# A change to a kernel

A Trainium2 kernel in raw Bass. Each change is traced through the code before it is run; then its result is given, and at the end why.

## The inputs

The reference program's inputs, by name, type and shape:

~~~text
x: float32 [1250, 512]
src: int32 [20000]
dst: int32 [20000]
edge_attr_8: float32 [20000, 8]
edge_type_2: int32 [20000]
edge_weight: float32 [20000]
L0_gnn_weight: float32 [512, 512]
L0_gnn_bias: float32 [512]
L1_gnn_basis1: float32 [30, 512, 512]
L1_gnn_att1: float32 [2, 30]
L1_gnn_gate_w1: float32 [2, 512, 1]
L1_gnn_root1: float32 [512, 512]
L1_gnn_bias1: float32 [512]
L1_gnn_basis2: float32 [30, 512, 512]
L1_gnn_att2: float32 [2, 30]
L1_gnn_gate_w2: float32 [2, 512, 1]
L1_gnn_root2: float32 [512, 512]
L1_gnn_bias2: float32 [512]
L2_gnn_W: float32 [512, 512]
L2_gnn_b: float32 [512]
L3_gnn_Wq: float32 [512, 512]
L3_gnn_bq: float32 [512]
L3_gnn_Wk: float32 [512, 512]
L3_gnn_bk: float32 [512]
L3_gnn_Wv: float32 [512, 512]
L3_gnn_bv: float32 [512]
L3_gnn_Wo: float32 [512, 512]
L3_gnn_bo: float32 [512]
~~~

## The kernel

This version passes the check below. Parts that the changes do not touch are left out, as marked.

~~~python
from contextlib import ExitStack
import concourse.bass as bass
from concourse import mybir
F32 = mybir.dt.float32
F16 = mybir.dt.float16
BF16 = mybir.dt.bfloat16
I32 = mybir.dt.int32
ALU = mybir.AluOpType
ACT = mybir.ActivationFunctionType
AX = mybir.AxisListType
P = 128
NODES = 1250
NT = -(-NODES // P)
NN = NT * P
D = 512
FT = D // P
EDGES = 20000
EC = 125
CH = EDGES // EC
HALF = CH // 2
HEADS = 8
DK = D // HEADS
BASES = 30
BJ = BASES * FT
RELS = 2
EPS = 1e-5
ROWB = 320
NROWB = NN // ROWB
CW = 10
TT = NN // CW
MA = 4
MB = CW * HEADS
MH = MB + CW * MA
PIECES = [(0, 512), (512, 1024), (1024, NN)]
HOTS = 8
BIG = 1e30
MSCALE = 64.0
LAST = NODES - (NT - 1) * P
def gnn_resnorm(nc, a, out):
    ctx = ExitStack()
    with ctx:
        def sb(name, shape, dt):
            return ctx.enter_context(nc.sbuf_tensor(name, shape, dt))
        def sem(name):
            return ctx.enter_context(nc.semaphore(name))
        def dram(name, shape, dt):
            return nc.dram_tensor(name, shape, dt, kind="Internal").ap()
        adj_d = dram("adj_d", (NN * MA, NN), F32)
        bias_d = dram("bias_d", (NN * HEADS, NN), F32)
        w_d = [dram(f"w_d{i}", (RELS * FT, P, D), F32) for i in range(2)]
# ... lines 51 to 55 left out
        XX = sb("XX", [P, NT * D + FT * NN], F32)
        X = XX[:, 0:NT * D].rearrange("p (k f) -> p k f", k=NT)
        XT = XX[:, NT * D:].rearrange("p (f n) -> p f n", f=FT)
        R1 = sb("R1", [P, 2 * NT * NN], F16)
        R2 = sb("R2", [P, NT * NN], F32)
        R3 = sb("R3", [P, RELS * FT * NN], F32)
        W = sb("W", [P, 3, FT, D], F32)
        ident = sb("ident", [P, P], F32)
        ident16 = sb("ident16", [P, P], F16)
        ones = sb("ones", [P, P], F32)
        brow = sb("brow", [1, D], F32)
        stat = sb("stat", [P, 16], F32)
        gw = sb("gw", [P, 2, FT, RELS], F32)
        gate = sb("gate", [P, NT, RELS], F32)
        dis = sb("dis", [P, NT], F32)
        degs = sb("degs", [P, NT], F32)
        dis16 = sb("dis16", [P, 2, NT], F16)
# ... lines 73 to 75 left out
        w_b = W[:, :, :, :].rearrange("p a b c -> p (a b c)")
        r1 = R1[:, :]
        r2 = R2[:, :]
        r3 = R3[:, :]
# ... lines 80 to 112 left out
        def tmp(n):
            nonlocal o
            o += n
            assert o <= 6 * NN
            return r3[:, o - n:o]
# ... lines 118 to 149 left out
        CT = R1[:, :].rearrange("p (r k n) -> p r k n", r=2, k=NT)
        A0 = R2[:, :].rearrange("p (k n) -> p k n", k=NT)
        GX = r2[:, 0:NT * D * RELS].bitcast(F16).rearrange("p (r q k f) -> p r q k f", r=RELS, q=2, k=NT)
        XR = r2[:, 0:NT * D].rearrange("p (k f) -> p k f", k=NT)
        YT = R3[:, :].rearrange("p (r f n) -> p r f n", r=RELS, f=FT)
        trow = r2[0:1, NT * D * RELS:NT * D * RELS + NN]
        LNT = r2[:, NT * D * RELS + NN:NT * D * RELS + NN + 2 * D].rearrange("p (s f) -> p s f", s=2)
        SUP = R3[:, 0:NT * D].rearrange("p (k f) -> p k f", k=NT)
# ... lines 158 to 163 left out
        def halves(region, slot, n):
            return region[0:n, slot * HEADS * NN // 2:(slot + 1) * HEADS * NN // 2].bitcast(F16).rearrange(
                "p (h n) -> p h n", h=HEADS)
        QHH = halves(r2, 0, P)
        QL = halves(r2, 1, DK + 1)
        KHL = halves(r3, 0, P)
        KH = halves(r3, 1, DK + 1)
        r1f = R1[:, :].bitcast(F32)
        VA = r1f[:, NT * NN // 2:NT * NN // 2 + NT * HEADS * (DK + 1)].rearrange(
# ... lines 173 to 180 left out
        yT = XT
        HB = 2 * ROWB
        ER = r1f[:, 0:2 * HB].rearrange("p (s n) -> p s n", s=2)
        BR = r1f[:, 2 * HB:6 * HB].rearrange("p (s n) -> p s n", s=4)
# ... lines 185 to 187 left out
        PS = ctx.enter_context(nc.psum_tensor("PS", [P, 8, 512], F32))
        def mm_out(b, n, m=P):
            return PS[0:m, b, 0:n]
# ... lines 191 to 210 left out
        ct_made = sem("ct_made")
        a0_made = sem("a0_made")
        wgt_in = sem("wgt_in")
        x_in = [sem(f"x_in{i}") for i in range(4)]
        agg_done = sem("agg_done")
        agg_free = sem("agg_free")
        z_done = sem("z_done")
        x_made = sem("x_made")
        bias_in = sem("bias_in")
        xt_done = sem("xt_done")
        xt_made = sem("xt_made")
        gate_done = sem("gate_done")
        gate_made = sem("gate_made")
        hi_made = sem("hi_made")
        lo_made = sem("lo_made")
# ... lines 226 to 229 left out
        q_done = sem("q_done")
        qkh_made = sem("qkh_made")
        qkl_made = sem("qkl_made")
        qk_copied = sem("qk_copied")
        v_made = sem("v_made")
        mt_done = sem("mt_done")
        mask_made = sem("mask_made")
        s_done = sem("s_done")
# ... lines 238 to 270 left out
        def within(v, least, most):
            return nc.s_assert_within(v, least, most,
                                      skip_runtime_bounds_check_because="made on the chip from chunk numbers")
        def tile_ranges(eng, t4):
            ap = tab[:, bass.ds(t4 * 4, 4)]
            _, vals = nc.values_load_multi_w_load_instructions(ap, engines=(eng.engine,), min_val=0,
                                                                max_val=2 ** 31 - 1)
            ranges = []
            for p in vals:
                first = within((p >> 8) & 255, 0, CH - 2)
                end = within(first + (p & 255), 2, CH)
                ranges.append((first, end, eng.snap(p >> 16)))
            return ranges
        def flat(ap):
            return ap.rearrange("p a b -> p (a b)")
        RELS_OF = [1, 2, 2, 1]
        GROUPS = [0] + [FT * r for r in RELS_OF[1:]]
        AGG0 = [NROWB * sum(GROUPS[:s]) for s in range(5)]
        PARTS0 = [NT * sum(RELS_OF[1:s]) for s in range(4)]
        NORMS = {0: 0, 2: 1, 3: 2, 4: 3}
        @block.sync
        def _(sp):
# ... lines 293 to 308 left out
            def load_basis(layer, step, h):
                src = a[f"basis{layer + 1}"].rearrange("b (j t) n -> (b j) t n", j=FT)
                sp.dma_start(basis[0:BJ, h, :, :], src[:, bass.ds(step * 4, 4), :]).then_inc(basis_in[h], 16)
# ... lines 312 to 326 left out
            def matrices_in(k, first, slot):
                sp.dma_start(adjin[:, slot, :, :], adj_d.rearrange("(n m) r -> n m r", m=MA)[
                    bass.ds(k * P, P), first:first + 2, :]).then_inc(adj_in[slot], 16)
            for layer in range(2):
# ... lines 331 to 338 left out
                else:
                    for j in range(4):
                        sp.wait_ge(stored[j], 32 * 17)
                    with sp.Fori(0, NT // 2) as k:
                        for q in range(3):
                            group(1, k * 3 + (16 + q), k * 3 + q, True)
                        sp.wait_ge(ct_made, k * RELS + 1)
                        matrices_in(k, 0, 0)
                    group(1, 31, 15, False)
# ... lines 348 to 350 left out
                    x_in[k // 3], 16)
            sp.wait_ge(x_pad, 1)
            sp.dma_start(X[0:LAST, NT - 1, :], a["x"][(NT - 1) * P:NODES, :]).then_inc(x_in[3], 16)
            def load_w(slot, src):
                sp.dma_start(W[:, slot, :, :], src.rearrange("(t p) n -> p t n", p=P)).then_inc(wgt_in, 16)
            def load_b(name):
                sp.dma_start(brow[:, :], a[name].rearrange("(u n) -> u n", u=1)).then_inc(bias_in, 16)
            load_w(0, a["W0"])
            load_b("b0")
            for j in range(4):
                sp.wait_ge(stored[j], 32 * 33)
# ... lines 362 to 370 left out
            for i in range(2):
                sp.wait_ge(z_done, NT * (i + 1))
                sp.wait_ge(x_made, NT * (i + 1))
                if i == 0:
                    sp.dma_start(x1_d, X[:, :, :].rearrange("p k f -> p (k f)")).then_inc(x1_out, 16)
                for r in range(RELS):
                    sp.dma_start(W[:, r, :, :], w_d[i][FT * r:FT * (r + 1), :, :].rearrange("t p n -> p t n")).then_inc(
                        wgt_in, 16)
                load_w(2, a[f"root{i + 1}"])
                load_b(f"bias{i + 1}")
            sp.wait_ge(agg_done, AGG0[3])
            sp.wait_ge(x1_out, 16)
            sp.dma_start(XR.rearrange("p k f -> p (k f)"), x1_d).then_inc(x1_in, 16)
            sp.wait_ge(z_done, NT * 3)
            load_w(0, a["W2"])
            load_b("b2")
            sp.wait_ge(z_done, NT * 4)
            load_w(0, a["Wq"])
            load_w(1, a["Wk"])
            load_w(2, a["Wv"])
            load_b("bv")
            for o_ in range(FT):
                hs = slice(2 * o_, 2 * o_ + 2)
                sp.wait_ge(qkh_made, 6 * o_ + 6)
                sp.dma_start(QHH[DK:P, hs, :], QHH[0:DK, hs, :]).then_inc(qk_copied, 16)
                sp.dma_start(KH[0:DK, hs, :], KHL[0:DK, hs, :]).then_inc(qk_copied, 16)
            sp.wait_ge(mx_made, 1)
            sp.dma_start(max_d, mxT[0:NT * HEADS, :]).then_inc(mxd, 16)
            sp.wait_ge(mxd, 16)
            sp.dma_start(QL[DK:DK + 1, :, :].rearrange("p h (k n) -> p h k n", n=P),
                         max_d.rearrange("(u k h) n -> u h k n", u=1, h=HEADS)).then_inc(mrow_in, 16)
            load_w(0, a["Wo"])
            sp.wait_ge(v_made, NT)
            load_b("bo")
            def store_den(rb, h):
                g = rb * HEADS + h
                sp.wait_ge(y_made, g * 2 + 6)
                sp.dma_start(den_d[h:h + 1, bass.ds(rb * HB, HB)], den[:, h % 2, :]).then_inc(den_out[h % 2], 16)
            def on_partitions(m, rb, h):
                return m[h:h + 1, bass.ds(rb * HB, HB)].rearrange("u (p n) -> (u p) n", p=P)
            def load_den(rb, h):
                sp.wait_ge(den_out[h % 2], rb * (8 * HEADS) + 16 * (h // 2 + 2))
                sp.dma_start(denp, on_partitions(den_d, rb, h)).then_inc(den_in, 16)
            def store_rden(rb, h):
                sp.wait_ge(rden_made, rb * HEADS + (h + 1))
                sp.dma_start(on_partitions(rden_d, rb, h), denp).then_inc(rden_out, 16)
            def spread_rden(rb, h):
                sp.wait_ge(rden_out, rb * (16 * HEADS) + 16 * (h + 1))
                sp.wait_ge(yn_made, rb * HEADS + (h + 1))
                sp.dma_start(rden[DK * (h % 2):DK * (h % 2 + 1), :],
                             rden_d[h:h + 1, bass.ds(rb * HB, HB)].broadcast_to([DK, HB])).then_inc(rden_in[h % 2], 16)
# ... lines 422 to 441 left out
        def _(pool):
# ... lines 443 to 457 left out
            pool.affine_select(out=upper, in_=upper, compare_op=ALU.is_ge, fill=0.0,
                               base=0, pattern=[[1, TT]], channel_multiplier=-1).then_inc(const, 1)
            pool.wait_ge(ready, 3)
            pool.tensor_tensor(ownH[0:EC, :, MB:MH].rearrange("p c (w m) -> p c w m", m=MA),
                               eq[0:EC, :, :].rearrange("p c (w u) -> p c w u", u=1).broadcast_to([EC, CH, CW, MA]),
                               valA[0:EC, :, :].rearrange("p c (u m) -> p c u m", u=1).broadcast_to([EC, CH, CW, MA]),
                               ALU.mult).then_inc(owna_made, 1)
            pool.wait_ge(a_built, 1)
            pool.memset(X[:, NT - 1, :], 0.0).then_inc(x_pad, 1)
            pool.wait_ge(z_done, 4 * NT)
            pool.memset(KH[DK:DK + 1, :, :], MSCALE).then_inc(pool_made, 1)
            pool.wait_ge(pool_made, 1)
            pool.memset(VA[:, :, :, DK:DK + 1], 1.0).then_inc(pool_made, 1)
            pool.sem_inc(yn_made, 2)
            with pool.Fori(0, 2) as rb:
                for h in range(HEADS):
                    rows, cols = slice(DK * (h % 2), DK * (h % 2 + 1)), bass.ds(rb * HB, HB)
                    d, y = rden[rows, :], yT[rows, h // 2, cols]
                    pool.wait_ge(rden_in[h % 2], rb * (8 * HEADS) + 16 * (h // 2 + 1))
                    pool.wait_ge(y_made, rb * (2 * HEADS) + (2 * h + 6))
                    pool.tensor_tensor(y, y, d, ALU.mult).then_inc(yn_made, 1)
        CONST = 12
        EDGE_LOADS = 12
        @block.vector
        def _(dve):
            V = nc.vector
            chain = [0]
            def step(ins):
                chain[0] += 1
                ins.then_inc(vs, 1)
                dve.wait_ge(vs, chain[0])
# ... lines 489 to 515 left out
                                 iota16[0:EC, 0:CW].rearrange("p (u w) -> p u w", u=1).broadcast_to([EC, CH, CW]),
                                 ALU.is_equal))
            V.tensor_copy(rowf[0:EC, 0:1], rowf[0:EC, 0:1]).then_inc(ready, 1)
            V.tensor_scalar(valA[0:EC, :, 0], typ_i[0:EC, :], 0, None, ALU.is_equal)
            V.tensor_scalar(valA[0:EC, :, 1], typ_i[0:EC, :], 0, None, ALU.not_equal)
            step(V.tensor_copy(valA[0:EC, :, 2], wgt[0:EC, :]))
            V.tensor_tensor(valA[0:EC, :, 3], wgt[0:EC, :], valA[0:EC, :, 2], ALU.subtract)
# ... lines 523 to 576 left out
            def make(rng, t4, j):
                lo, hi, off = rng
                with dve.Fori(lo, hi) as c:
                    v = c + off
                    dve.wait_ge(hot_used, v + 1)
                    V.tensor_scalar(flat(hot[0:EC, bass.ds(v & (HOTS - 1), 1), :]), iota16[0:EC, :],
                                    base[0:EC, bass.ds(t4, 1), j], key[0:EC, bass.ds(c, 1)], ALU.add,
                                    ALU.is_equal).then_inc(hot_made, 1)
# ... lines 585 to 593 left out
            def norm(s, i):
                dve.wait_ge(z_done, s * NT + i + 1)
                z = mm_out(4 + i % 2, D)
                r = (LNT if s else LNT0)[:, i % 2, :]
                if s == 3:
                    step(V.scalar_tensor_tensor(r, z, dis[:, i:i + 1], X[:, i, :], ALU.mult, ALU.add))
                elif s == 2:
                    step(V.tensor_tensor(r, z, XR[:, i, :], ALU.add))
                else:
                    step(V.tensor_tensor(r, z, X[:, i, :], ALU.add))
                step(V.bn_stats(bns, r))
                V.bn_aggr(mv, bns).then_inc(var_made, 1)
                dve.wait_ge(std_made, NORMS[s] * NT + i + 1)
                step(V.reciprocal(rstd, std))
                V.tensor_scalar(X[:, i, :], r, mv[:, 0:1], rstd, ALU.subtract, ALU.mult).then_inc(x_made, 1)
                dve.wait_ge(x_made, s * NT + i + 1)
            def low_parts(done, rels, scale):
                for r in range(rels):
                    for k in range(NT):
                        done += 1
                        dve.wait_ge(hi_made, done)
                        V.scalar_tensor_tensor(GX[:, r, 1, k, :], X[:, k, :], scale(k, r), GX[:, r, 0, k, :],
                                               ALU.mult, ALU.subtract).then_inc(lo_made, 1)
            for i in range(NT):
                norm(0, i)
            for layer in range(2):
                dve.wait_ge(gate_made, layer + 1)
                low_parts(layer * NT * RELS, RELS, lambda k, r: gate[:, k, r:r + 1])
            dve.wait_ge(agg_done, AGG0[3])
            ct = R1[:, :]
            step(V.tensor_tensor(ct[:, 0:NT * NN], ct[:, 0:NT * NN], ct[:, NT * NN:], ALU.add))
            step(V.tensor_copy(ct[:, NT * NN:], ct[:, 0:NT * NN]))
# ... lines 626 to 632 left out
            dve.wait_ge(deg_done, 1)
            V.tensor_copy(degs[:, :], mm_out(0, NT)).then_inc(deg_copied, 1)
            dve.wait_ge(dis_made, 1)
            step(V.reciprocal(dis[:, :], dis[:, :]))
            step(V.tensor_copy(dis16[:, 0, :], dis[:, :]))
            V.tensor_tensor(dis16[:, 1, :], dis[:, :], dis16[:, 0, :], ALU.subtract).then_inc(s2, 1)
            low_parts(2 * NT * RELS, 1, lambda k, r: dis[:, k:k + 1])
            for i in range(NT):
                norm(3, i)
            for g in range(2 * FT * 3):
                o_, which, p_ = g // 6, g // 3 % 2, g % 3
                lo, hi = PIECES[p_]
# ... lines 645 to 670 left out
            def reciprocals(rb, h):
                dve.wait_ge(den_in, rb * (16 * HEADS) + 16 * (h + 1))
                V.tensor_scalar(denp, denp, 1e-30, None, ALU.max).then_inc(den_made, 1)
                dve.wait_ge(den_made, rb * HEADS + (h + 1))
                V.reciprocal(denp, denp).then_inc(rden_made, 1)
# ... lines 676 to 688 left out
        def _(act):
            S = nc.scalar
# ... lines 691 to 700 left out
            def group(t4):
                rngs = tile_ranges(act, t4)
                for j in range(4):
                    lo, hi, off = rngs[j]
                    act.wait_ge(hot_used, hi + off + HOTS)
                    act.wait_ge(stored[j], t4 * 32 + 32)
                    S.activation(stage[0:MH, j, :], PS[0:MH, 3 * (j % 2):3 * (j % 2) + 3, :].rearrange(
                        "p a b -> p (a b)")[:, 0:NN], ACT.Copy).then_inc(staged[j], 1)
                    if j % 2:
                        act.wait_ge(w_done, t4 * 2 + (j // 2 + 1))
                        act.wait_ge(w_stored, t4 * 64 + 16)
                        S.activation(wst[:, j // 2, :], PS[:, 6 + j // 2, :], ACT.Copy).then_inc(w_copied, 1)
            def counts(k, slot, n):
                act.wait_ge(adj_in[slot], n)
                for r in range(RELS):
                    S.activation(flat(CT[:, r, bass.ds(k, 1), :]), adjin[:, slot, r, :], ACT.Copy).then_inc(
                        ct_made, 1)
# ... lines 718 to 727 left out
            def deviation(s, i):
                act.wait_ge(var_made, NORMS[s] * NT + i + 1)
                S.activation(std, mv[:, 1:2], ACT.Sqrt, bias=eps).then_inc(std_made, 1)
            def normed_and_turned(s, n):
                for i in range(NT + 1):
                    if i < NT:
                        deviation(s, i)
                    if i >= 1:
                        transposed(n, i - 1)
                    if s == 0 and i % 2 and i < NT:
                        m = NT + i // 2
                        counts(m - NT // 2, m % 2, 16 * (m // 2 + 1 + (NT // 2 if m % 2 == 0 else 0)))
            def aggregated(s):
                with act.Fori(0, NROWB) as rb:
                    for g in range(GROUPS[s]):
                        act.wait_ge(agg_done, rb * GROUPS[s] + (AGG0[s] + g + 1))
                        S.activation(YT[:, g // FT, g % FT, bass.ds(rb * ROWB, ROWB)], PS[:, g % 4, 0:ROWB],
                                     ACT.Copy).then_inc(agg_free, 1)
                    if s == 3:
                        act.wait_ge(deg_done, rb + 2)
                        S.activation(trow[:, bass.ds(rb * ROWB, ROWB)], PS[0:1, 4, 0:ROWB], ACT.Copy).then_inc(
                            t_made, 1)
            def transposed(n, i):
                act.wait_ge(xt_done, n + i + 1)
                S.activation(XT[:, :, i * P:(i + 1) * P], PS[:, 6 + i % 2, :].rearrange("p (a b) -> p a b", a=FT),
                             ACT.Copy).then_inc(xt_made, 1)
            def high_parts(rels, scale):
                for r in range(rels):
                    for k in range(NT):
                        S.activation(GX[:, r, 0, k, :], X[:, k, :], ACT.Copy, scale=scale(k, r)).then_inc(hi_made, 1)
            for i in range(NT + 2):
                if i < NT:
                    transposed(0, i)
                if i >= 2:
                    act.wait_ge(sup_done, i - 1)
                    S.activation(SUP[:, i - 2, :], mm_out(i % 4, D), ACT.Copy).then_inc(sup_made, 1)
            normed_and_turned(0, NT)
            for layer in range(2):
                act.wait_ge(gate_done, NT * (layer + 1))
                S.activation(gate[:, :, :].rearrange("p a b -> p (a b)"), mm_out(0, NT * RELS), ACT.Sigmoid).then_inc(
                    gate_made, 1)
                act.wait_ge(gate_made, layer + 1)
# ... lines 770 to 790 left out
            for g in range(2 * FT * 3):
                o_, which, p_ = g // 6, g // 3 % 2, g % 3
                lo, hi = PIECES[p_]
                act.wait_ge(q_done, g + 1)
                for e in range(2):
                    h = 2 * o_ + e
                    ins = S.activation((QHH, KHL)[which][0:DK, h, lo:hi], PS[DK * e:DK * (e + 1), g % 4, 0:hi - lo],
                                       ACT.Identity, bias=qkb[:, which, h:h + 1])
                ins.then_inc(qkh_made, 1)
            for i in range(NT):
                act.wait_ge(q_done, 2 * FT * 3 + i + 1)
                S.activation(VA[:, i, :, 0:DK], mm_out(4 + i % 2, D).rearrange("p (h e) -> p h e", h=HEADS),
                             ACT.Copy).then_inc(v_made, 1)
            act.sem_inc(e_made, 2)
            act.sem_inc(y_made, 4)
            for i in range(2):
                act.sem_inc(den_out[i], 16)
            act.wait_ge(mxk_made, 1)
            def head_out(rb, h):
                g = rb * HEADS + h
                act.wait_ge(pv_done, g * NT + (NT + 4))
                b0 = 4 + 2 * (h % 2)
                S.activation(yT[DK * (h % 2):DK * (h % 2 + 1), h // 2, bass.ds(rb * HB, HB)].rearrange(
                    "p (a b) -> p a b", a=2), PS[0:DK, b0:b0 + 2, 0:ROWB], ACT.Copy).then_inc(y_made, 1)
                act.wait_ge(den_out[h % 2], rb * (8 * HEADS) + 16 * (h // 2 + 1))
                S.activation(den[:, h % 2, :].rearrange("p (a b) -> p a b", a=2), PS[DK:DK + 1, b0:b0 + 2, 0:ROWB],
                             ACT.Copy).then_inc(y_made, 1)
# ... lines 818 to 832 left out
        def _(pe):
            T = nc.tensor
# ... lines 835 to 852 left out
                def visit(c, first):
                    v = c + off
                    pe.wait_ge(hot_made, v + 1)
                    for q, part in enumerate((ownH, ownL)):
                        for b, (p0, p1) in enumerate(PIECES):
                            ins = T.matmul(mm_out(3 * (j % 2) + b, p1 - p0, (MH, MB)[q]),
                                           flat(part[0:EC, bass.ds(c, 1), :]),
                                           flat(hot[0:EC, bass.ds(v & (HOTS - 1), 1), p0:p1]),
                                           start=first and q == 0, stop=True, skip_group_check=True)
                    ins.then_inc(hot_used, 1)
# ... lines 863 to 865 left out
            def mix(layer, h, n):
                pe.wait_ge(basis_in[h], n * 16 + 16)
                pe.wait_ge(w_copied, n * 2 + 1)
                for c in range(4):
                    ins = T.matmul(PS[32 * c:32 * c + RELS * FT, 6 + h, :],
                                   attbd[0:BJ, layer, :, :].rearrange("p r j -> p (r j)"),
                                   basis[0:BJ, h, c, :], start=True, stop=True, skip_group_check=True)
                ins.then_inc(w_done, 1)
# ... lines 874 to 883 left out
            def aggregate(s):
                with pe.Fori(0, NROWB) as rb:
                    cols = bass.ds(rb * ROWB, ROWB)
                    if s == 3:
                        pe.wait_ge(t_made, rb + 1)
                    for g in range(GROUPS[s]):
                        r, f = divmod(g, FT)
                        pe.wait_ge(agg_free, rb * GROUPS[s] + (AGG0[s] + g + 1))
                        fs = slice(f * P, (f + 1) * P)
                        for k in range(NT):
                            rel = r if s < 3 else 1
                            if f == 0:
                                pe.wait_ge(hi_made, PARTS0[s] + r * NT + k + 1)
                                pe.wait_ge(lo_made, PARTS0[s] + r * NT + k + 1)
                            for q in range(2):
                                ins = T.matmul(mm_out(g % 4, ROWB), GX[:, r, q, k, fs], CT[:, rel, k, cols],
                                               start=k == 0 and q == 0, stop=k == NT - 1 and q == 1)
                        ins.then_inc(agg_done, 1)
                    if s == 3:
                        for k in range(NT):
                            for q in range(2):
                                ins = T.matmul(PS[0:1, 4, 0:ROWB], dis16[:, q, k:k + 1], CT[:, 1, k, cols],
                                               start=k == 0 and q == 0, stop=k == NT - 1 and q == 1)
                        ins.then_inc(deg_done, 1)
            def project(s, i):
                if s == 4 or i >= 2:
                    pe.wait_ge(x_made, max(s * NT, s * NT + i - 1))
                rows = slice(i * P, (i + 1) * P)
                terms = []
                if s == 0:
                    terms = [(A0[:, k, rows], SUP[:, k, :]) for k in range(NT)]
                elif s == 4:
                    terms = [(yT[:, f, rows], W[:, 0, f, :]) for f in range(FT)]
                else:
                    for r in range(RELS_OF[s]):
                        terms += [(YT[:, r, f, rows], W[:, r, f, :]) for f in range(FT)]
                    if s in (1, 2):
                        terms += [(XT[:, f, rows], W[:, 2, f, :]) for f in range(FT)]
                terms.append((trow[:, rows] if s == 3 else ones[0:1, :], brow[:, :]))
                for n, (lhs, rhs) in enumerate(terms):
                    ins = T.matmul(mm_out(4 + i % 2, D), lhs, rhs, start=n == 0, stop=n == len(terms) - 1)
                ins.then_inc(z_done, 1)
            def turn(s, n, i):
                if s >= 0:
                    pe.wait_ge(x_made, s * NT + i + 1)
                if n + i >= 2:
                    pe.wait_ge(xt_made, n + i - 1)
                for f in range(FT):
                    ins = T.transpose(PS[:, 6 + i % 2, f * P:(f + 1) * P], X[:, i, f * P:(f + 1) * P], ident[:, :])
                ins.then_inc(xt_done, 1)
            def gates(layer, i):
                pe.wait_ge(xt_made, NT * (layer + 1) + i + 1)
                for f in range(FT):
                    ins = T.matmul(PS[:, 0, RELS * i:RELS * (i + 1)], XT[:, f, i * P:(i + 1) * P],
                                   gw[:, layer, f, :], start=f == 0, stop=f == FT - 1)
                ins.then_inc(gate_done, 1)
            pe.sem_inc(agg_free, 4)
            for j in (2, 3):
# ... lines 942 to 961 left out
            for i in range(NT + 3):
# ... lines 963 to 966 left out
                if i >= 3:
                    gates(0, i - 3)
            pe.wait_ge(ct_made, NT * RELS + 1)
            for layer in range(2):
                pe.wait_ge(gate_made, layer + 1)
                aggregate(1 + layer)
                pe.wait_ge(wgt_in, 16 * (1 + 3 * (layer + 1)))
                pe.wait_ge(bias_in, 16 * (layer + 2))
                pe.wait_ge(agg_free, AGG0[layer + 2] + 4)
                for i in range(NT + 3):
                    if i < NT:
# ... lines 978 to 987 left out
            ins.then_inc(deg_done, 1)
            pe.wait_ge(s2, 1)
            aggregate(3)
            pe.wait_ge(wgt_in, 16 * 8)
            pe.wait_ge(bias_in, 16 * 4)
            pe.wait_ge(agg_free, AGG0[4] + 4)
            pe.wait_ge(t_made, NROWB + 1)
            for i in range(NT + 2):
                if i < NT:
                    project(3, i)
                if i >= 2:
                    turn(3, 3 * NT, i - 2)
            pe.wait_ge(xt_made, 4 * NT)
            pe.wait_ge(wgt_in, 16 * 11)
            pe.wait_ge(bias_in, 16 * 5)
            for g in range(2 * FT * 3):
                o_, which, p_ = g // 6, g // 3 % 2, g % 3
                lo, hi = PIECES[p_]
                if g >= 4:
                    pe.wait_ge(qkl_made, g - 3)
                for f in range(FT):
                    ins = T.matmul(mm_out(g % 4, hi - lo), W[:, which, f, o_ * P:(o_ + 1) * P], XT[:, f, lo:hi],
                                   start=f == 0, stop=f == FT - 1)
                ins.then_inc(q_done, 1)
            for i in range(NT):
                if i >= 2:
                    pe.wait_ge(v_made, i - 1)
                for f in range(FT):
                    T.matmul(mm_out(4 + i % 2, D), XT[:, f, i * P:(i + 1) * P], W[:, 2, f, :], start=f == 0,
                             stop=False)
                T.matmul(mm_out(4 + i % 2, D), ones[0:1, :], brow[:, :], start=False, stop=True).then_inc(q_done, 1)
            pe.wait_ge(v_made, NT)
            pe.wait_ge(qkl_made, 2 * FT * 3)
            pe.wait_ge(qk_copied, 32 * FT)
            turned = PS[:, 6:8, :].rearrange("p a b -> p (a b)").bitcast(F16)
            for i in range(NT):
                if i >= 1:
                    pe.wait_ge(s_used, (i - 1) * HEADS + 1)
                for k in range(NT):
                    ins = T.transpose(turned[:, k * P:(k + 1) * P], CT[:, 0, k, i * P:(i + 1) * P], ident16[:, :])
                ins.then_inc(mt_done, 1)
                for h in range(HEADS):
# ... lines 1030 to 1033 left out
                        ins = T.matmul(mm_out(3 * (idx % 2) + b, hi - lo), QHH[:, h, i * P:(i + 1) * P],
                                       KHL[:, h, lo:hi], start=True, stop=True)
                    ins.then_inc(s_done, 1)
            pe.wait_ge(mxk_made, 1)
            T.transpose(mm_out(0, P, NT * HEADS), mxk, ident[:, :]).then_inc(mxt_done, 1)
            pe.sem_inc(pv_done, 4)
            pe.wait_ge(mrow_in, 16)
            pe.wait_ge(pool_made, 2)
            pe.wait_ge(mx_made, 1)
            def scores(rb, n):
                h, j = divmod(n, NT)
                pe.wait_ge(e_made, rb * (HEADS * NT) + (n + 1))
                for k, (key, query) in enumerate(((KHL, QHH), (KH, QL))):
                    for b in range(2):
                        ins = T.matmul(mm_out(2 * (n % 2) + b, ROWB), key[:, h, j * P:(j + 1) * P],
                                       query[:, h, bass.ds(rb * HB + b * ROWB, ROWB)], start=k == 0, stop=k == 1)
                ins.then_inc(st_done, 1)
# ... lines 1051 to 1062 left out
                                       BR[:, n % 4, b * ROWB:(b + 1) * ROWB], start=j == 0, stop=j == NT - 1)
                    ins.then_inc(pv_done, 1)
            pe.wait_ge(yn_made, 2 * HEADS + 2)
            pe.wait_ge(wgt_in, 16 * 12)
            pe.wait_ge(bias_in, 16 * 6)
            for i in range(NT):
                project(4, i)
def kernel(**inputs):
# ... lines 1071 to 1101 left out
    for name, v in laid.items():
        arrays[f"in_{name}"] = np.ascontiguousarray(v)
        aps[name] = nc.dram_tensor(f"in_{name}", v.shape, mybir.dt.from_np(v.dtype), kind="ExternalInput").ap()
    out = nc.dram_tensor("out", (NODES, D), F32, kind="ExternalOutput").ap()
# ... lines 1106 to 1109 left out
~~~

## The check

Each version is built for the chip and then run in the instruction-level simulator with its race detector on. The run must end, and the outputs must be finite and agree with the reference within bounds. A version can fail by a data race, a semaphore race, a deadlock, NaN or inf, wrong values, a read of memory that it has not written, or a refusal by the build. The simulator fills memory that was never written with NaN and refuses most reads of bytes that still belong to an earlier tile.

## Change 1, to the kernel above

~~~diff
--- before.py
+++ after.py
@@ -66,6 +66,7 @@
         brow = sb("brow", [1, D], F32)
         stat = sb("stat", [P, 16], F32)
         gw = sb("gw", [P, 2, FT, RELS], F32)
+        gw16 = sb("gw16", [P, 2, 2, FT, RELS], F16)
         gate = sb("gate", [P, NT, RELS], F32)
         dis = sb("dis", [P, NT], F32)
         degs = sb("degs", [P, NT], F32)
@@ -151,7 +152,15 @@
         A0 = R2[:, :].rearrange("p (k n) -> p k n", k=NT)
         GX = r2[:, 0:NT * D * RELS].bitcast(F16).rearrange("p (r q k f) -> p r q k f", r=RELS, q=2, k=NT)
         XR = r2[:, 0:NT * D].rearrange("p (k f) -> p k f", k=NT)
-        YT = R3[:, :].rearrange("p (r f n) -> p r f n", r=RELS, f=FT)
+        YT = r3.bitcast(F16).rearrange("p (r q f n) -> p r q f n", r=RELS, q=2, f=FT)
+        XT16 = XX[:, NT * D:].bitcast(F16).rearrange("p (q f n) -> p q f n", q=2, f=FT)
+        W16 = w_b.bitcast(F16).rearrange("p (s q f n) -> p s q f n", s=3, q=2, f=FT)
+        def whole(region, at):
+            return region[:, at:at + FT * D].rearrange("p (f n) -> p f n", f=FT)
+        w_early = whole(r2, 2 * NT * D)
+        HALVED = [(w_early, 0), (w_early, 1), (w_early, 2)] * 2 + [
+            (whole(r2, NT * D), 0), (whole(r2, NT * D + FT * D), 1), (whole(r3, 4 * NN), 2),
+            (whole(r3, 8 * NN - FT * D), 0)]
         trow = r2[0:1, NT * D * RELS:NT * D * RELS + NN]
         LNT = r2[:, NT * D * RELS + NN:NT * D * RELS + NN + 2 * D].rearrange("p (s f) -> p s f", s=2)
         SUP = R3[:, 0:NT * D].rearrange("p (k f) -> p k f", k=NT)
@@ -219,6 +228,10 @@
         bias_in = sem("bias_in")
         xt_done = sem("xt_done")
         xt_made = sem("xt_made")
+        xth_made = sem("xth_made")
+        yth_made = sem("yth_made")
+        w16h_made = sem("w16h_made")
+        w16_made = sem("w16_made")
         gate_done = sem("gate_done")
         gate_made = sem("gate_made")
         hi_made = sem("hi_made")
@@ -231,6 +244,7 @@
         qkh_made = sem("qkh_made")
         qkl_made = sem("qkl_made")
         qk_copied = sem("qk_copied")
+        v_done = sem("v_done")
         v_made = sem("v_made")
         mt_done = sem("mt_done")
         mask_made = sem("mask_made")
@@ -286,6 +300,7 @@
         RELS_OF = [1, 2, 2, 1]
         GROUPS = [0] + [FT * r for r in RELS_OF[1:]]
         AGG0 = [NROWB * sum(GROUPS[:s]) for s in range(5)]
+        THREE = [(0, 0), (1, 0), (0, 1)]
         PARTS0 = [NT * sum(RELS_OF[1:s]) for s in range(4)]
         NORMS = {0: 0, 2: 1, 3: 2, 4: 3}
         @block.sync
@@ -351,11 +366,11 @@
                     x_in[k // 3], 16)
             sp.wait_ge(x_pad, 1)
             sp.dma_start(X[0:LAST, NT - 1, :], a["x"][(NT - 1) * P:NODES, :]).then_inc(x_in[3], 16)
-            def load_w(slot, src):
-                sp.dma_start(W[:, slot, :, :], src.rearrange("(t p) n -> p t n", p=P)).then_inc(wgt_in, 16)
+            def load_whole(dst, src):
+                sp.dma_start(dst, src.rearrange("(t p) n -> p t n", p=P)).then_inc(wgt_in, 16)
             def load_b(name):
                 sp.dma_start(brow[:, :], a[name].rearrange("(u n) -> u n", u=1)).then_inc(bias_in, 16)
-            load_w(0, a["W0"])
+            load_whole(W[:, 0, :, :], a["W0"])
             load_b("b0")
             for j in range(4):
                 sp.wait_ge(stored[j], 32 * 33)
@@ -374,21 +389,23 @@
                 if i == 0:
                     sp.dma_start(x1_d, X[:, :, :].rearrange("p k f -> p (k f)")).then_inc(x1_out, 16)
                 for r in range(RELS):
-                    sp.dma_start(W[:, r, :, :], w_d[i][FT * r:FT * (r + 1), :, :].rearrange("t p n -> p t n")).then_inc(
+                    if 3 * i + r:
+                        sp.wait_ge(w16_made, 3 * i + r)
+                    sp.dma_start(w_early, w_d[i][FT * r:FT * (r + 1), :, :].rearrange("t p n -> p t n")).then_inc(
                         wgt_in, 16)
-                load_w(2, a[f"root{i + 1}"])
+                sp.wait_ge(w16_made, 3 * i + 2)
+                load_whole(w_early, a[f"root{i + 1}"])
                 load_b(f"bias{i + 1}")
             sp.wait_ge(agg_done, AGG0[3])
             sp.wait_ge(x1_out, 16)
             sp.dma_start(XR.rearrange("p k f -> p (k f)"), x1_d).then_inc(x1_in, 16)
             sp.wait_ge(z_done, NT * 3)
-            load_w(0, a["W2"])
+            for n, name in enumerate(("W2", "Wq", "Wk", "Wv")):
+                load_whole(HALVED[6 + n][0], a[name])
             load_b("b2")
             sp.wait_ge(z_done, NT * 4)
-            load_w(0, a["Wq"])
-            load_w(1, a["Wk"])
-            load_w(2, a["Wv"])
             load_b("bv")
+            sp.wait_ge(w16_made, len(HALVED))
             for o_ in range(FT):
                 hs = slice(2 * o_, 2 * o_ + 2)
                 sp.wait_ge(qkh_made, 6 * o_ + 6)
@@ -399,8 +416,8 @@
             sp.wait_ge(mxd, 16)
             sp.dma_start(QL[DK:DK + 1, :, :].rearrange("p h (k n) -> p h k n", n=P),
                          max_d.rearrange("(u k h) n -> u h k n", u=1, h=HEADS)).then_inc(mrow_in, 16)
-            load_w(0, a["Wo"])
-            sp.wait_ge(v_made, NT)
+            load_whole(W[:, 1, :, :], a["Wo"])
+            sp.wait_ge(v_made, 2 * NT)
             load_b("bo")
             def store_den(rb, h):
                 g = rb * HEADS + h
@@ -464,6 +481,15 @@
                                ALU.mult).then_inc(owna_made, 1)
             pool.wait_ge(a_built, 1)
             pool.memset(X[:, NT - 1, :], 0.0).then_inc(x_pad, 1)
+            for n, (src, slot) in enumerate(HALVED):
+                pool.wait_ge(wgt_in, 16 * (n + 2))
+                if n == len(HALVED) - 1:
+                    pool.wait_ge(z_done, 4 * NT)
+                pool.tensor_copy(W16[:, slot, 0, :, :], src).then_inc(w16h_made, 1)
+                pool.wait_ge(w16h_made, n + 1)
+                pool.tensor_tensor(W16[:, slot, 1, :, :], src, W16[:, slot, 0, :, :], ALU.subtract).then_inc(
+                    w16_made, 1)
+            pool.wait_ge(w16_made, len(HALVED))
             pool.wait_ge(z_done, 4 * NT)
             pool.memset(KH[DK:DK + 1, :, :], MSCALE).then_inc(pool_made, 1)
             pool.wait_ge(pool_made, 1)
@@ -516,6 +542,8 @@
                                  iota16[0:EC, 0:CW].rearrange("p (u w) -> p u w", u=1).broadcast_to([EC, CH, CW]),
                                  ALU.is_equal))
             V.tensor_copy(rowf[0:EC, 0:1], rowf[0:EC, 0:1]).then_inc(ready, 1)
+            step(V.tensor_copy(gw16[:, 0, :, :, :], gw[:, :, :, :]))
+            V.tensor_tensor(gw16[:, 1, :, :, :], gw[:, :, :, :], gw16[:, 0, :, :, :], ALU.subtract)
             V.tensor_scalar(valA[0:EC, :, 0], typ_i[0:EC, :], 0, None, ALU.is_equal)
             V.tensor_scalar(valA[0:EC, :, 1], typ_i[0:EC, :], 0, None, ALU.not_equal)
             step(V.tensor_copy(valA[0:EC, :, 2], wgt[0:EC, :]))
@@ -614,11 +642,32 @@
                         dve.wait_ge(hi_made, done)
                         V.scalar_tensor_tensor(GX[:, r, 1, k, :], X[:, k, :], scale(k, r), GX[:, r, 0, k, :],
                                                ALU.mult, ALU.subtract).then_inc(lo_made, 1)
-            for i in range(NT):
-                norm(0, i)
+            def turned_low(n, i):
+                dve.wait_ge(xth_made, n + i + 1)
+                V.tensor_tensor(XT16[:, 1, :, i * P:(i + 1) * P],
+                                PS[:, 6 + i % 2, :].rearrange("p (a b) -> p a b", a=FT),
+                                XT16[:, 0, :, i * P:(i + 1) * P], ALU.subtract).then_inc(xt_made, 1)
+            def normed_and_turned_low(s, n):
+                for i in range(NT + 2):
+                    if i < NT:
+                        norm(s, i)
+                    if i >= 2:
+                        turned_low(n, i - 2)
+            def aggregated_low(s):
+                with dve.Fori(0, NROWB) as rb:
+                    for g in range(GROUPS[s]):
+                        dve.wait_ge(yth_made, rb * GROUPS[s] + (AGG0[s] + g + 1))
+                        V.tensor_tensor(YT[:, g // FT, 1, g % FT, bass.ds(rb * ROWB, ROWB)], PS[:, g % 4, 0:ROWB],
+                                        YT[:, g // FT, 0, g % FT, bass.ds(rb * ROWB, ROWB)],
+                                        ALU.subtract).then_inc(agg_free, 1)
+            normed_and_turned_low(0, 0)
             for layer in range(2):
                 dve.wait_ge(gate_made, layer + 1)
                 low_parts(layer * NT * RELS, RELS, lambda k, r: gate[:, k, r:r + 1])
+                aggregated_low(1 + layer)
+                if layer == 0:
+                    for i in range(NT):
+                        turned_low(NT, i)
             dve.wait_ge(agg_done, AGG0[3])
             ct = R1[:, :]
             step(V.tensor_tensor(ct[:, 0:NT * NN], ct[:, 0:NT * NN], ct[:, NT * NN:], ALU.add))
@@ -637,8 +686,8 @@
             step(V.tensor_copy(dis16[:, 0, :], dis[:, :]))
             V.tensor_tensor(dis16[:, 1, :], dis[:, :], dis16[:, 0, :], ALU.subtract).then_inc(s2, 1)
             low_parts(2 * NT * RELS, 1, lambda k, r: dis[:, k:k + 1])
-            for i in range(NT):
-                norm(3, i)
+            aggregated_low(3)
+            normed_and_turned_low(3, 2 * NT)
             for g in range(2 * FT * 3):
                 o_, which, p_ = g // 6, g // 3 % 2, g % 3
                 lo, hi = PIECES[p_]
@@ -741,23 +790,25 @@
                 with act.Fori(0, NROWB) as rb:
                     for g in range(GROUPS[s]):
                         act.wait_ge(agg_done, rb * GROUPS[s] + (AGG0[s] + g + 1))
-                        S.activation(YT[:, g // FT, g % FT, bass.ds(rb * ROWB, ROWB)], PS[:, g % 4, 0:ROWB],
-                                     ACT.Copy).then_inc(agg_free, 1)
+                        S.activation(YT[:, g // FT, 0, g % FT, bass.ds(rb * ROWB, ROWB)], PS[:, g % 4, 0:ROWB],
+                                     ACT.Copy).then_inc(yth_made, 1)
                     if s == 3:
                         act.wait_ge(deg_done, rb + 2)
                         S.activation(trow[:, bass.ds(rb * ROWB, ROWB)], PS[0:1, 4, 0:ROWB], ACT.Copy).then_inc(
                             t_made, 1)
             def transposed(n, i):
                 act.wait_ge(xt_done, n + i + 1)
-                S.activation(XT[:, :, i * P:(i + 1) * P], PS[:, 6 + i % 2, :].rearrange("p (a b) -> p a b", a=FT),
-                             ACT.Copy).then_inc(xt_made, 1)
+                S.activation(XT16[:, 0, :, i * P:(i + 1) * P],
+                             PS[:, 6 + i % 2, :].rearrange("p (a b) -> p a b", a=FT), ACT.Copy).then_inc(xth_made, 1)
             def high_parts(rels, scale):
                 for r in range(rels):
                     for k in range(NT):
                         S.activation(GX[:, r, 0, k, :], X[:, k, :], ACT.Copy, scale=scale(k, r)).then_inc(hi_made, 1)
             for i in range(NT + 2):
                 if i < NT:
-                    transposed(0, i)
+                    act.wait_ge(xt_done, i + 1)
+                    S.activation(XT[:, :, i * P:(i + 1) * P],
+                                 PS[:, 6 + i % 2, :].rearrange("p (a b) -> p a b", a=FT), ACT.Copy).then_inc(xt_made, 1)
                 if i >= 2:
                     act.wait_ge(sup_done, i - 1)
                     S.activation(SUP[:, i - 2, :], mm_out(i % 4, D), ACT.Copy).then_inc(sup_made, 1)
@@ -797,10 +848,12 @@
                     ins = S.activation((QHH, KHL)[which][0:DK, h, lo:hi], PS[DK * e:DK * (e + 1), g % 4, 0:hi - lo],
                                        ACT.Identity, bias=qkb[:, which, h:h + 1])
                 ins.then_inc(qkh_made, 1)
-            for i in range(NT):
-                act.wait_ge(q_done, 2 * FT * 3 + i + 1)
-                S.activation(VA[:, i, :, 0:DK], mm_out(4 + i % 2, D).rearrange("p (h e) -> p h e", h=HEADS),
-                             ACT.Copy).then_inc(v_made, 1)
+            for n in range(2 * NT):
+                i, half = divmod(n, 2)
+                act.wait_ge(v_done, n + 1)
+                S.activation(VA[:, i, 4 * half:4 * half + 4, 0:DK],
+                             PS[:, 7, 128:128 + D // 2].rearrange("p (h e) -> p h e", h=4), ACT.Copy).then_inc(
+                                 v_made, 1)
             act.sem_inc(e_made, 2)
             act.sem_inc(y_made, 4)
             for i in range(2):
@@ -913,12 +966,12 @@
                 if s == 0:
                     terms = [(A0[:, k, rows], SUP[:, k, :]) for k in range(NT)]
                 elif s == 4:
-                    terms = [(yT[:, f, rows], W[:, 0, f, :]) for f in range(FT)]
+                    terms = [(yT[:, f, rows], W[:, 1, f, :]) for f in range(FT)]
                 else:
                     for r in range(RELS_OF[s]):
-                        terms += [(YT[:, r, f, rows], W[:, r, f, :]) for f in range(FT)]
+                        terms += [(YT[:, r, p, f, rows], W16[:, r, q, f, :]) for p, q in THREE for f in range(FT)]
                     if s in (1, 2):
-                        terms += [(XT[:, f, rows], W[:, 2, f, :]) for f in range(FT)]
+                        terms += [(XT16[:, p, f, rows], W16[:, 2, q, f, :]) for p, q in THREE for f in range(FT)]
                 terms.append((trow[:, rows] if s == 3 else ones[0:1, :], brow[:, :]))
                 for n, (lhs, rhs) in enumerate(terms):
                     ins = T.matmul(mm_out(4 + i % 2, D), lhs, rhs, start=n == 0, stop=n == len(terms) - 1)
@@ -933,9 +986,10 @@
                 ins.then_inc(xt_done, 1)
             def gates(layer, i):
                 pe.wait_ge(xt_made, NT * (layer + 1) + i + 1)
-                for f in range(FT):
-                    ins = T.matmul(PS[:, 0, RELS * i:RELS * (i + 1)], XT[:, f, i * P:(i + 1) * P],
-                                   gw[:, layer, f, :], start=f == 0, stop=f == FT - 1)
+                for n, (p, q) in enumerate(THREE):
+                    for f in range(FT):
+                        ins = T.matmul(PS[:, 0, RELS * i:RELS * (i + 1)], XT16[:, p, f, i * P:(i + 1) * P],
+                                       gw16[:, q, layer, f, :], start=n == 0 and f == 0, stop=n == 2 and f == FT - 1)
                 ins.then_inc(gate_done, 1)
             pe.sem_inc(agg_free, 4)
             for j in (2, 3):
@@ -970,7 +1024,7 @@
             for layer in range(2):
                 pe.wait_ge(gate_made, layer + 1)
                 aggregate(1 + layer)
-                pe.wait_ge(wgt_in, 16 * (1 + 3 * (layer + 1)))
+                pe.wait_ge(w16_made, 3 * (layer + 1))
                 pe.wait_ge(bias_in, 16 * (layer + 2))
                 pe.wait_ge(agg_free, AGG0[layer + 2] + 4)
                 for i in range(NT + 3):
@@ -988,7 +1042,7 @@
             ins.then_inc(deg_done, 1)
             pe.wait_ge(s2, 1)
             aggregate(3)
-            pe.wait_ge(wgt_in, 16 * 8)
+            pe.wait_ge(w16_made, 7)
             pe.wait_ge(bias_in, 16 * 4)
             pe.wait_ge(agg_free, AGG0[4] + 4)
             pe.wait_ge(t_made, NROWB + 1)
@@ -998,31 +1052,37 @@
                 if i >= 2:
                     turn(3, 3 * NT, i - 2)
             pe.wait_ge(xt_made, 4 * NT)
-            pe.wait_ge(wgt_in, 16 * 11)
+            pe.wait_ge(w16_made, 9)
             pe.wait_ge(bias_in, 16 * 5)
             for g in range(2 * FT * 3):
                 o_, which, p_ = g // 6, g // 3 % 2, g % 3
                 lo, hi = PIECES[p_]
                 if g >= 4:
                     pe.wait_ge(qkl_made, g - 3)
-                for f in range(FT):
-                    ins = T.matmul(mm_out(g % 4, hi - lo), W[:, which, f, o_ * P:(o_ + 1) * P], XT[:, f, lo:hi],
-                                   start=f == 0, stop=f == FT - 1)
+                for n, (p, q) in enumerate(THREE):
+                    for f in range(FT):
+                        ins = T.matmul(mm_out(g % 4, hi - lo), W16[:, 1 + which, q, f, o_ * P:(o_ + 1) * P],
+                                       XT16[:, p, f, lo:hi], start=n == 0 and f == 0, stop=n == 2 and f == FT - 1)
                 ins.then_inc(q_done, 1)
-            for i in range(NT):
-                if i >= 2:
-                    pe.wait_ge(v_made, i - 1)
-                for f in range(FT):
-                    T.matmul(mm_out(4 + i % 2, D), XT[:, f, i * P:(i + 1) * P], W[:, 2, f, :], start=f == 0,
-                             stop=False)
-                T.matmul(mm_out(4 + i % 2, D), ones[0:1, :], brow[:, :], start=False, stop=True).then_inc(q_done, 1)
-            pe.wait_ge(v_made, NT)
+            def values(i, half):
+                n = 2 * i + half
+                if n:
+                    pe.wait_ge(v_made, n)
+                cols = slice(half * D // 2, (half + 1) * D // 2)
+                for m, (p, q) in enumerate(THREE):
+                    for f in range(FT):
+                        T.matmul(PS[:, 7, 128:128 + D // 2], XT16[:, p, f, i * P:(i + 1) * P], W16[:, 0, q, f, cols],
+                                 start=m == 0 and f == 0, stop=False)
+                T.matmul(PS[:, 7, 128:128 + D // 2], ones[0:1, :], brow[:, cols], start=False,
+                         stop=True).then_inc(v_done, 1)
+            pe.wait_ge(w16_made, len(HALVED))
             pe.wait_ge(qkl_made, 2 * FT * 3)
             pe.wait_ge(qk_copied, 32 * FT)
             turned = PS[:, 6:8, :].rearrange("p a b -> p (a b)").bitcast(F16)
             for i in range(NT):
                 if i >= 1:
                     pe.wait_ge(s_used, (i - 1) * HEADS + 1)
+                    pe.wait_ge(v_made, 2 * i)
                 for k in range(NT):
                     ins = T.transpose(turned[:, k * P:(k + 1) * P], CT[:, 0, k, i * P:(i + 1) * P], ident16[:, :])
                 ins.then_inc(mt_done, 1)
@@ -1034,9 +1094,12 @@
                         ins = T.matmul(mm_out(3 * (idx % 2) + b, hi - lo), QHH[:, h, i * P:(i + 1) * P],
                                        KHL[:, h, lo:hi], start=True, stop=True)
                     ins.then_inc(s_done, 1)
+                    if h in (2, 5):
+                        values(i, h // 3)
             pe.wait_ge(mxk_made, 1)
             T.transpose(mm_out(0, P, NT * HEADS), mxk, ident[:, :]).then_inc(mxt_done, 1)
             pe.sem_inc(pv_done, 4)
+            pe.wait_ge(v_made, 2 * NT)
             pe.wait_ge(mrow_in, 16)
             pe.wait_ge(pool_made, 2)
             pe.wait_ge(mx_made, 1)
~~~

### Trace

1. Hunks in order.
   - `gw16` is a new fp16 SBUF tile.
   - `YT`, `XT16` and `W16` become fp16 views of R3, the upper half of XX, and W. `w_early` and `HALVED` name staging places in R2 and R3.
   - New semaphores: `xth_made`, `yth_made`, `w16h_made`, `w16_made`, `v_done`.
   - Sync: weights are loaded to staging. W2, Wq, Wk and Wv are issued together, and Wo goes to W slot 1.
   - Pool: a loop splits each weight into high and low parts.
   - Vector: builds `gw16` and the low parts of XT and YT. It now increments `xt_made` and `agg_free`.
   - Scalar: writes the high parts. V evacuation goes by halves from bank 7.
   - Tensor: three-term products. V moves into the score loop at bank 7, columns 128..383.

2. View sizes. The upper half of XX is 5120 fp32, or 10240 fp16 = 2·4·1280. R3 is 10240 fp32, or 20480 fp16 = 2·2·4·1280. W is 6144 fp32, or 12288 fp16 = 3·2·4·512. All fit. Growth is 64 bytes per partition for `gw16`.

3. Does `w_early` hit live data? It is r2[10240:12288]. `GX` ends at 10240. `trow` (10240:11520) and `LNT` (11520:12544) overlap it. `norm(2)` writes `LNT` only after `z_done` 21, and `project(2,0)` follows `pe.wait_ge(w16_made, 3 * (layer + 1))` = 6, when Pool has finished with the staging. `trow` is written later still. `A0` is in R2 too, but the first load follows `sp.wait_ge(z_done, NT * (i + 1))` = 10, after its last reader. These overlaps are ordered.

4. The later staging: W2 at r2[5120:7168], Wq at r2[7168:9216], Wk at r3[5120:7168], Wv at r3[8192:10240]. All are issued after `z_done` 30, when relation 1 of `GX` and `YT` is dead. Stage 3 uses only relation 0, r2[0:5120] and r3[0:5120]. `QL` lies on the first two places, but the Q products follow `w16_made` 9. `KH` lies on the others. The DMA into it follows `sp.wait_ge(w16_made, len(HALVED))`, and the Pool memset has the same wait. No clash appears.

5. W16 slots. The n=0 write to slot 0 comes after `wgt_in` 32, whose load followed `z_done` 10, so fp32 W0 is dead. Layer 2's loads follow `z_done` 20. For n=9, slot 0 still holds W2 until stage 3 ends, and `if n == len(HALVED) - 1: pool.wait_ge(z_done, 4 * NT)` covers it. Wo enters slot 1 after `mx_made`, past the last Q product.

6. XT counts. The first ten `xt_made` come from Scalar. Then `turned_low(0, i)` waits `xth_made` i+1 and raises `xt_made` to 11..20. Layer 0 uses `turned_low(NT, i)` for 21..30, and stage 3 uses 2·NT for 31..40, matching `pe.wait_ge(xt_made, 4 * NT)`. Bank 6+i%2 is read by Scalar, then by Vector after `xth_made`, then rewritten after `xt_made`. The two readers never meet.

7. Does stage 0 deadlock? At Tensor trip 5, `turn` of tile 3 needs `turned_low` of tile 1, which Vector runs after `norm(0,3)`, needing `z_done` 4; that is already there. `gates(0,2)` needs `turned_low` of tile 2, after `norm(0,4)`, needing `z_done` 5 and Scalar's `deviation(0,4)`, which follows its transposition of tile 2. Both precede. The last trips, with i=10, 11, 12, only drain. No cycle is seen.

8. Aggregation. For g=0, Scalar copies bank 0, `yth_made` 1 lets Vector subtract, and `agg_free` 5 frees the bank for g=4. At the end `AGG0[s+1] + 4` is met by the initial 4 plus every Vector increment. This closes.

9. V in the score loop. `turned` covers bank 6 and fp32 columns 0..127 of bank 7; V covers 128..383 of the same bank. `pe.wait_ge(v_made, 2 * i)` keeps the next transposes off Scalar's read. `values(i, half)` waits `v_made` 2i+half, so the group is not restarted early. Does Vector still read the mask from bank 7 at h=2? The waits deciding this are left out (the lines before the score matmul), so it stays open. `VA` starts at r1f 6400, the dead second half of `CT`, and `pe.wait_ge(v_made, 2 * NT)` covers its consumers.

10. Now `wgt_in`, trip by trip. W0 gives 16. For n=0 Pool waits 32 with one load in flight. The next load waits `w16_made` 1, so n=1 waits 48 with one in flight, and likewise up to n=5, which waits 112. Each of these values names one DMA.

11. Trips n=6 to 9. After `z_done` 30 Sync runs `for n, name in enumerate(("W2", "Wq", "Wk", "Wv")): load_whole(HALVED[6 + n][0], a[name])` with no wait between, all incrementing `wgt_in`. The counter goes from 112 to 176. Pool waits 128 for W2, 144 for Wq, 160 for Wk and 176 for Wv.

12. Can 128 be reached without W2 complete? Each of the 128-partition loads runs on 16 SDMA engines, each posting +1. The Trainium skill's page "DMA: Bandwidth & Descriptors" says completion is not FIFO per issuing engine, and that with two DMAs in flight sharing one semaphore the wait for the first can pass on the second's early increments. For example 14 parts of W2 plus 2 of Wq make 128. Then `pool.tensor_copy(W16[:, slot, 0, :, :], src)` reads r2[5120:7168] while two shares are still landing.

13. Does another line order them? Pool's only guard before the n=6 read is `pool.wait_ge(wgt_in, 16 * (n + 2))`. `load_b("b2")` comes after the loads on another semaphore, and Sync's `w16_made` waits before the loads stand only in the earlier loop. Only 176, the total, is unambiguous. The removed code issued W2 alone before `wait_ge(wgt_in, 16 * 8)` and waited for the Q, K and V group only at its total, 16 * 11. The diff thus makes intermediate waits on a shared counter.

14. Remaining places. `gw16` is written by Vector before its long chain of later signals to Tensor; the load of `gw` lies in left-out lines. Pool touches SBUF only, as required. The Wo wait at 16 * 12 counts 1+6+4+1 = 12 loads. `project(4)` reads W slot 1, matching the new destination.

15. Weighing. Waits 128, 144 and 160 can be met by increments of different DMAs on every run, whatever the timing turns out to be. The possible early read of staging follows from the same cause, and the race is met first as an ambiguous wait. The unseen mask wait in step 9 is only possible. The forecast is a semaphore race on `wgt_in` at the n=6 trip.

Verdict before the run: it fails with a semaphore race (chance of passing: 14 in 100).

### Result

The version failed with a semaphore race.

~~~text
SemaphoreRace: Pool (I-1556) waits for semaphore $130 wgt_in >= 128, which can be met by SP (I-660) (incremented it to 128) and also by SP (I-663) (incremented it to 176): on hardware the wait may pass after either.
~~~

## Trying a fix

Steps 11 to 13 found this fault. Pool's `wgt_in >= 128` is its n=6 wait. SP's I-660 brings the count to 128 and I-663 to 176, the four unseparated loads. Pool must therefore wait for the group's total, 16 * 11, which also mends 144 and 160.

~~~diff
--- before.py
+++ after.py
@@ -483,5 +483,5 @@
             pool.memset(X[:, NT - 1, :], 0.0).then_inc(x_pad, 1)
             for n, (src, slot) in enumerate(HALVED):
-                pool.wait_ge(wgt_in, 16 * (n + 2))
+                pool.wait_ge(wgt_in, 16 * (n + 2 if n < 6 else len(HALVED) + 1))
                 if n == len(HALVED) - 1:
                     pool.wait_ge(z_done, 4 * NT)
~~~

At 176 all eleven loads must have landed, and Wo is issued only after `w16_made` 10, so no later increment can stand in. None of the four loads waits on Pool after trip 5, so no cycle arises. The six earlier waits keep one load in flight. The risk is a fault hidden so far, such as the mask still being read from bank 7 or an unseen line's count; most of the printed orderings close, so passing is likelier. Chance of passing: 70 in 100.

The patched version passed the check.

The pass confirms that the total closes the race on `wgt_in`; it says nothing of a chip, on which the patched version was not run. The patch cures the fault but adds more order than needed: splitting W2, and so stage 3 behind `pe.wait_ge(w16_made, 7)`, now waits for Wq, Wk and Wv as well. That gives up the overlap of W2's split with those loads. The check asked for no other edit.

## Why change 1 failed

A wait for at least a count on a shared DMA semaphore is safe when each increment it does not count is ordered after the wait, or after the increments that it counts. The increments of Wq, Wk and Wv were ordered after neither for the wait at 128. The rule is the check's, and the skill page "DMA: Bandwidth & Descriptors" gives the hardware reason.

A chip can be harmed: that page reports stale partitions on trn2 from exactly such sharing, so Pool could split W2, Wq or Wk too early. This kernel was not run on one.

The trace in hindsight. Steps 11 to 13 decided it. Recounted: 112 + 4·16 = 176, 14 + 2 shares lift 112 to 128, and 1+6+4+1 = 12 loads, so the wait for Wo at `16 * 12` stands unchanged.

Step 9 left open whether Vector still reads the mask in bank 7, because the deciding waits are left out. The patch does not touch that place and the patched version passes, so the checker has no objection to it; the chip was not run. Step 7 took the lag of `turn` from left-out lines, and step 14 left the load of `gw` open; the pass shows that neither stops the simulator.

To carry over. When a change issues several DMAs back to back on one semaphore, check every consumer's wait: every increment that the wait does not count must be ordered after the wait or after the increments that it counts. Where loads on the semaphore are in flight together, the wait can take their total, the later load can be held back, or each load can have its own semaphore.
